# A change to a kernel

A Trainium2 kernel in raw Bass. Each change is traced through the code before it is run; then its result is given, and at the end why.

## The inputs

From the reference program:

~~~python
kernel_name = 'mk_prb_d2_jaxref_r8_e8c3ec'
~~~

The reference program's inputs, by name, type and shape:

~~~text
L0_attn_x: float32 [8, 512, 128]
L0_attn_W_qkv: float32 [384, 128]
L0_attn_W_o: float32 [128, 128]
L0_attn_log_gamma: float32 [16]
L0_ffn_Wqkv: float32 [6, 128, 3072]
L0_ffn_q_scale: float32 [6, 64]
L0_ffn_k_scale: float32 [6, 64]
L0_ffn_Wo: float32 [6, 1024, 128]
L0_ffn_ln_g: float32 [6, 128]
L0_ffn_ln_b: float32 [6, 128]
L0_ffn_W1: float32 [6, 128, 682]
L0_ffn_b1: float32 [6, 682]
L0_ffn_W2: float32 [6, 341, 128]
L0_ffn_b2: float32 [6, 128]
L1_attn_wq_w: float32 [128, 128]
L1_attn_wq_b: float32 [128]
L1_attn_wk_w: float32 [128, 128]
L1_attn_wk_b: float32 [128]
L1_attn_wv_w: float32 [128, 128]
L1_attn_wv_b: float32 [128]
L1_attn_wo_w: float32 [128, 128]
L1_attn_wo_b: float32 [128]
L1_ffn_W_fc: float32 [512, 128]
L1_ffn_ln_w: float32 [512]
L1_ffn_ln_b: float32 [512]
L1_ffn_W_proj: float32 [128, 512]
~~~

## The kernel

This version passes the check below. Parts that the changes do not touch are left out, as marked.

~~~python
import concourse.bass as bass
from concourse import mybir
from contextlib import ExitStack
import numpy as np
FP32 = mybir.dt.float32
BF16 = mybir.dt.bfloat16
F32R = mybir.dt.float32r
ALU = mybir.AluOpType
ACT = mybir.ActivationFunctionType
AX = mybir.AxisListType
D = 128
SEQS = 8
L = 512
TOK = SEQS * L
CH = 512
TILE = 128
TPS = L // TILE
# ... lines 18 to 22 left out
QUADS = HEADS * SLOT // 128
# ... lines 24 to 30 left out
HID = 341
# ... lines 32 to 42 left out
def layernorm_stage(nc, ps, sem, tag, src, dst, ones, eps, src2=None):
    with ExitStack() as c:
# ... lines 45 to 53 left out
        with nc.Block() as block:
            @block.tensor
            def _(pe):
                with pe.Fori(0, SEQS) as i:
                    if src2 is not None:
                        pe.wait_ge(summed, i + 1)
                    nc.tensor.matmul(ps[:, bass.ds(i * CH, CH)], ones[:, :], src(i),
                                     start=True, stop=True).then_inc(mean_done, 1)
                with pe.Fori(0, SEQS) as i:
                    pe.wait_ge(squared, i + 1)
                    nc.tensor.matmul(ps[:, bass.ds(i * CH, CH)], ones[:, :], sq[:, bass.ds(i * CH, CH)],
                                     start=True, stop=True).then_inc(var_done, 1)
            @block.vector
            def _(dve):
# ... lines 68 to 70 left out
                with dve.Fori(0, SEQS) as i:
                    dve.wait_ge(mean_done, i + 1)
                    nc.vector.tensor_tensor(dst(i), src(i), ps[:, bass.ds(i * CH, CH)],
# ... lines 74 to 82 left out
            def _(act):
# ... lines 84 to 86 left out
                with act.Fori(0, SEQS) as i:
                    act.wait_ge(var_done, i + 1)
                    nc.scalar.activation(sd[:, bass.ds(i * CH, CH)], ps[:, bass.ds(i * CH, CH)], ACT.Sqrt,
                                         bias=eps[:, 0:1]).then_inc(std_done, 1)
def retention_stage(nc, ps, sem, w, xn, xr, eps):
    with ExitStack() as c:
        def sb(name, shape, dt=FP32):
            return c.enter_context(nc.sbuf_tensor(f"ret_{name}", shape, dt))
# ... lines 95 to 111 left out
        at = sb("at", [128, 2, TPS, L])
# ... lines 113 to 123 left out
        proj_done = sem("ret_proj_done")
# ... lines 125 to 137 left out
        PQ = [ps[:, 0:CH], ps[:, CH:2 * CH]]
        PS = [ps[:, (2 + j) * CH:(3 + j) * CH] for j in range(TPS)]
        PY = ps[:, 6 * CH:7 * CH]
        PO = ps[:, 7 * CH:8 * CH]
        NQK = 2 * QUADS
        UNITS = NQK + 2 * TPS
        with nc.Block() as block:
# ... lines 145 to 154 left out
            def _(pool):
# ... lines 156 to 160 left out
                with pool.Fori(1, SEQS) as b:
                    pool.wait_ge(proj_done, b * UNITS)
                    nc.gpsimd.tensor_copy(xcur[:, :], xn(b)).then_inc(x_ready, 1)
            @block.tensor
            def _(pe):
# ... lines 166 to 172 left out
                def weigh(b, h):
# ... lines 174 to 176 left out
                    for j in range(TPS):
                        pe.wait_ge(weights_done, (b * HEADS + h) * TPS + (j + 1))
                        last = nc.tensor.matmul(PY[r:r + SLOT, j * TILE:L], vp[:, j, h * SLOT:(h + 1) * SLOT],
                                                at[:, h % 2, j, 0:L - j * TILE],
# ... lines 181 to 183 left out
                with pe.Fori(0, SEQS) as b:
                    pe.wait_ge(x_ready, b + 1)
                    for u in range(UNITS):
                        if u == 0:
                            pe.wait_ge(ksq_done, b * TPS)
                        elif u == 1:
                            pe.wait_ge(v_ready, b * TPS)
                        elif u < NQK + 2:
# ... lines 192 to 194 left out
                        if u < NQK:
                            g = u // 2
                            nc.tensor.matmul(PQ[u % 2], (wq, wk)[u % 2][:, g * 128:(g + 1) * 128], xcur[:, :],
                                             start=True, stop=True).then_inc(proj_done, 1)
                        else:
                            t = (u - NQK) // 2
                            rhs, n = ((wkc, 128), (wv, 512))[u % 2]
                            nc.tensor.matmul(PQ[u % 2][:, 0:n], xcur[:, t * TILE:(t + 1) * TILE], rhs[:, :],
                                             start=True, stop=True).then_inc(proj_done, 1)
# ... lines 204 to 217 left out
            def _(dve):
# ... lines 219 to 239 left out
                with dve.Fori(0, SEQS) as b:
                    for u in range(UNITS):
# ... lines 242 to 247 left out
                        elif u % 2 == 0:
# ... lines 249 to 251 left out
                        else:
                            dve.wait_ge(proj_done, b * UNITS + (u + 1))
# ... lines 254 to 261 left out
                    for h in range(HEADS):
                        for j in range(TPS):
# ... lines 264 to 268 left out
                            nc.vector.tensor_tensor(at[:, h % 2, j, 0:n], PS[j][:, o:o + n], decay[:, h, 0:n],
# ... lines 270 to 273 left out
            def _(act):
# ... lines 275 to 282 left out
                with act.Fori(0, SEQS) as b:
                    for u in range(NQK):
                        act.wait_ge(proj_done, b * UNITS + (u + 1))
                        nc.scalar.activation((qt, kt)[u % 2][:, u // 2, :], PQ[u % 2], ACT.Copy)
                        nc.scalar.activation(rest[:, u, :], PQ[u % 2], ACT.Copy,
                                             scale=split[:, u % 2, 1:2]).then_inc(qk_read, 1)
                    for t in range(TPS):
                        act.wait_ge(proj_done, b * UNITS + (NQK + 2 * t + 1))
# ... lines 291 to 294 left out
                    for g in range(QUADS):
                        act.wait_ge(y_done, b * HEADS + 4 * (g + 1))
                        nc.scalar.activation(yt[:, g, :], PY, ACT.Copy).then_inc(y_read, 1)
def softmax_stage(nc, ps, sem, w, xn, xr, ident):
    with ExitStack() as c:
        def sb(name, shape, dt=FP32):
            return c.enter_context(nc.sbuf_tensor(f"sm_{name}", shape, dt))
# ... lines 302 to 311 left out
        raw = sb("raw", [128, 2 * QUADS, L])
# ... lines 313 to 324 left out
        proj_done = sem("sm_proj_done")
# ... lines 326 to 342 left out
        PQ = [ps[:, 0:CH], ps[:, CH:2 * CH]]
        PS = [ps[:, (2 + j) * CH:(3 + j) * CH] for j in range(TPS)]
        PY = ps[:, 6 * CH:7 * CH]
        PO = ps[:, 7 * CH:8 * CH]
        UNITS = NP + TPS
        with nc.Block() as block:
# ... lines 349 to 356 left out
            def _(pool):
                nc.gpsimd.memset(nmax[:, :, :, :], 0.0).then_inc(nmax_zero, 1)
                nc.gpsimd.tensor_copy(xcur[:, :], xn(0)).then_inc(x_ready, 1)
                with pool.Fori(0, SEQS) as b:
                    for i in range(2 * QUADS):
                        pool.wait_ge(proj_read, b * UNITS + 2 * (i + 1))
                        nc.gpsimd.tensor_tensor(raw[:, i, :], raw[:, i, :], part[:, i, :],
                                                ALU.add).then_inc(rot_ready, 1)
                    pool.wait_ge(proj_done, b * UNITS + UNITS)
# ... lines 366 to 368 left out
            def _(pe):
                def maxima(b, g):
# ... lines 371 to 373 left out
                    elif g == 1:
# ... lines 375 to 418 left out
                with pe.Fori(0, SEQS) as b:
                    pe.wait_ge(x_ready, b + 1)
                    for u in range(UNITS):
                        pe.wait_ge(proj_read, b * UNITS + max(u - 1, 0))
                        if u < NP:
                            g, kind = (u // 2) % QUADS, 2 * (u // (2 * QUADS)) + u % 2
                            nc.tensor.matmul(PQ[u % 2], wp[:, kind, g * 128:(g + 1) * 128], xcur[:, :],
                                             start=True, stop=True).then_inc(proj_done, 1)
                        else:
                            t = u - NP
                            nc.tensor.matmul(PQ[u % 2], xcur[:, t * TILE:(t + 1) * TILE], wv[:, :],
                                             start=True, stop=True).then_inc(proj_done, 1)
# ... lines 431 to 449 left out
            def _(dve):
                dve.wait_ge(loaded, 144)
                dve.wait_ge(nmax_zero, 1)
                with dve.Fori(0, SEQS) as b:
# ... lines 454 to 458 left out
                    for u in range(UNITS):
                        dve.wait_ge(proj_done, b * UNITS + (u + 1))
                        if u < NP:
                            g, kind = (u // 2) % QUADS, 2 * (u // (2 * QUADS)) + u % 2
                            nc.vector.scalar_tensor_tensor((raw, part)[u % 2][:, u // 2, :], PQ[u % 2],
# ... lines 464 to 494 left out
            def _(act):
                act.wait_ge(loaded, 144)
                with act.Fori(0, SEQS) as b:
                    for i in range(2 * QUADS):
                        act.wait_ge(rot_ready, b * 2 * QUADS + (i + 1))
                        nc.scalar.activation(qk[:, i, :], raw[:, i, :], ACT.Copy)
                        nc.scalar.activation(part[:, i, :], raw[:, i, :], ACT.Copy,
                                             scale=split[:, i // QUADS, 1:2]).then_inc(hi_ready, 1)
                    for h in range(HEADS):
# ... lines 504 to 508 left out
                        if h % 4 == 3:
                            g = h // 4
                            act.wait_ge(y_done, b * HEADS + (h + 1))
                            nc.scalar.activation(yt[:, g, :], PY, ACT.Copy).then_inc(y_read, 1)
def transformer_stage(nc, ps, sem, w, xa, xb, ones, eps, ident):
    with ExitStack() as c:
        def sb(name, shape, dt=FP32):
            return c.enter_context(nc.sbuf_tensor(f"tr_{name}", shape, dt))
        NQKV = TPS * SEQS + 1
        UNITS = 8
        QKV0 = 3 * INNER
        wqkv = sb("wqkv", [128, QKV0])
        wo = sb("wo", [128, PAIRS, 128])
        w1 = sb("w1", [128, 2 * HID])
        w2 = sb("w2", [128, HT, 128])
        b1 = sb("b1", [128, 2 * HT])
        b2 = sb("b2", [128, 1])
        lng = sb("lng", [128, 1])
        lnb = sb("lnb", [128, 1])
        qks = sb("qks", [128, 2, DH])
        base = sb("base", [128, 4, TPS, DH])
        rope = sb("rope", [128, 4, TPS, DH])
        identb = sb("identb", [128, 128], BF16)
        mask = sb("mask", [128, 2, PAIRS * 2 * WIN], BF16)
        half = sb("half", [128, 2 * HEADS])
        xs = sb("xs", [128, 2, WIN + TILE])
        va = sb("va", [128, 2, INNER])
        vb = sb("vb", [128, 2, INNER])
        qm = sb("qm", [128, 2, 4, CH])
        raw = sb("raw", [128, 4, CH])
        sqr = sb("sqr", [128, 2, CH])
        ss = sb("ss", [128, 2 * HEADS])
        rn = sb("rn", [128, 2, 2 * HEADS])
        qt = sb("qt", [128, PAIRS, TILE])
        kt = sb("kt", [128, 2, PAIRS, WIN + TILE])
        mx = sb("mx", [128, 2, PAIRS])
        nb = sb("nb", [128, 2, PAIRS])
        pw = sb("pw", [128, HEADS + 1, 2 * WIN])
        rs = sb("rs", [128, HEADS])
        rr = sb("rr", [128, HEADS])
        pt = sb("pt", [128, HEADS, TILE])
        on = sb("on", [128, INNER])
        ot = sb("ot", [128, PAIRS, L])
        xf = sb("xf", [128, TOK])
        hb = sb("hb", [128, 2, HT, CH])
        fsq = ot[:, :, :].rearrange("p a b -> p (a b)")
        fsd = qm[:, :, :, :].rearrange("p a b c -> p (a b c)")
        const_loaded = sem("tr_const_loaded")
        pe_passed = sem("tr_pe_passed")
        dve_passed = sem("tr_dve_passed")
        pool_passed = sem("tr_pool_passed")
        attn_loaded = sem("tr_attn_loaded")
        mlp_loaded = sem("tr_mlp_loaded")
        init_done = sem("tr_init_done")
        scales_done = sem("tr_scales_done")
        xs_ready = sem("tr_xs_ready")
        proj_done = sem("tr_proj_done")
        v_copied = sem("tr_v_copied")
        rot_done = sem("tr_rot_done")
        raw_ready = sem("tr_raw_ready")
        ksq_done = sem("tr_ksq_done")
        qsq_done = sem("tr_qsq_done")
        ss_done = sem("tr_ss_done")
        pool_step = sem("tr_pool_step")
        q_ready = sem("tr_q_ready")
        norms_ready = sem("tr_norms_ready")
        k_ready = sem("tr_k_ready")
        turn_done = sem("tr_turn_done")
        turn_read = sem("tr_turn_read")
        kprev_done = sem("tr_kprev_done")
        scores_done = sem("tr_scores_done")
        max_done = sem("tr_max_done")
        bias_ready = sem("tr_bias_ready")
        exp_done = sem("tr_exp_done")
        again_done = sem("tr_again_done")
        pv_done = sem("tr_pv_done")
        rsum_done = sem("tr_rsum_done")
        on_ready = sem("tr_on_ready")
        wo_done = sem("tr_wo_done")
        xb_ready = sem("tr_xb_ready")
        xf_ready = sem("tr_xf_ready")
        mean_done = sem("tr_mean_done")
        centered = sem("tr_centered")
        squared = sem("tr_squared")
        var_done = sem("tr_var_done")
        std_done = sem("tr_std_done")
        rstd_done = sem("tr_rstd_done")
        normed = sem("tr_normed")
        xn_ready = sem("tr_xn_ready")
        hid_done = sem("tr_hid_done")
        gelu_done = sem("tr_gelu_done")
# ... lines 600 to 606 stand in the diff
        TURNS = 10
        LTURNS = TURNS * TPS * SEQS + 4
        MLPU = 2 * HT
        attn_weights = ((wqkv[:, :], "tr_wqkv"), (wo[:, :, :].rearrange("p a b -> p (a b)"), "tr_wo"))
        mlp_weights = ((w1[:, :], "tr_w1"), (w2[:, :, :].rearrange("p a b -> p (a b)"), "tr_w2"),
                       (b1[:, :], "tr_b1"), (b2[:, :], "tr_b2"), (lng[:, :], "tr_lng"), (lnb[:, :], "tr_lnb"))
        CONST_LOADS = 48
        ATTN_LOADS = 16 * (len(attn_weights) + 1)
        MLP_LOADS = 16 * len(mlp_weights)
        def tile_heads(ap):
            return ap.rearrange("p (h d) -> p h d", d=DH)
        with nc.Block() as block:
            @block.sync
            def _(sp):
                sp.dma_start(base[:, :, :, :], w["c_xpos"]).then_inc(const_loaded, 16)
                sp.dma_start(identb[:, :], w["c_identb"]).then_inc(const_loaded, 16)
                sp.dma_start(mask[:, :, :], w["c_mask"]).then_inc(const_loaded, 16)
                with sp.Fori(0, DEPTH) as l:
                    sp.wait_ge(xb_ready, l * 2 * SEQS)
                    for dst, name in attn_weights:
                        sp.dma_start(dst, w[name][bass.ds(l * 128, 128), :]).then_inc(attn_loaded, 16)
                    sp.dma_start(qks[:, :, :].rearrange("p a b -> p (a b)"),
                                 w["tr_qks"][bass.ds(l * 128, 128), :]).then_inc(attn_loaded, 16)
                    sp.wait_ge(xa_ready, l * SEQS)
                    for dst, name in mlp_weights:
                        sp.dma_start(dst, w[name][bass.ds(l * 128, 128), :]).then_inc(mlp_loaded, 16)
            @block.gpsimd
            def _(pool):
                def square_k(q, i):
                    pool.wait_ge(raw_ready, q * 4 + (i + 1))
                    if i == 0:
                        pool.wait_ge(ss_done, q * 2)
                    nc.gpsimd.tensor_tensor(sqr[:, i, :], raw[:, 2 + i, :], raw[:, 2 + i, :],
                                            ALU.mult).then_inc(ksq_done, 1)
                def inverse_norms(q, par, i):
                    cols = slice(HEADS, 2 * HEADS) if i == 0 else slice(0, HEADS)
                    pool.wait_ge(ss_done, q * 2 + (i + 1))
                    stand_alone(pool, pool_passed)
                    nc.gpsimd.tensor_scalar(ss[:, cols], ss[:, cols], 1e-24, None, ALU.max).then_inc(pool_step, 1)
                    pool.wait_ge(pool_step, q * 5 + (2 + 2 * i))
                    nc.gpsimd.tensor_tensor(rn[:, par, cols], ss[:, cols], half[:, cols],
                                            ALU.pow).then_inc(pool_step, 1)
                    pool.wait_ge(pool_step, q * 5 + (3 + 2 * i))
                def finish(q, par):
                    pool.wait_ge(rot_done, q * 4 + 2)
                    nc.gpsimd.tensor_tensor(qm[:, 0, 2:4, :], qm[:, 0, 2:4, :], qm[:, 1, 2:4, :],
                                            ALU.add).then_inc(pool_step, 1)
                    inverse_norms(q, par, 0)
                    k3 = qm[:, 0, 2:4, :].rearrange("p a (h d) -> p (a h) d", d=DH)
                    nc.gpsimd.tensor_tensor(k3, k3, rn[:, par, HEADS:].unsqueeze(2).broadcast_to([128, HEADS, DH]),
                                            ALU.mult).then_inc(k_ready, 1)
                    pool.wait_ge(rot_done, q * 4 + 4)
                    nc.gpsimd.tensor_tensor(qm[:, 0, 0:2, :], qm[:, 0, 0:2, :], qm[:, 1, 0:2, :],
                                            ALU.add).then_inc(q_ready, 1)
                    inverse_norms(q, par, 1)
                    stand_alone(pool, pool_passed)
                    nc.gpsimd.tensor_scalar(rn[:, par, 0:HEADS], rn[:, par, 0:HEADS], 8.0, None,
                                            ALU.mult).then_inc(norms_ready, 1)
                nc.gpsimd.memset(half[:, :], -0.5).then_inc(init_done, 1)
                nc.gpsimd.memset(kt[:, :, :, :], 0.0).then_inc(init_done, 1)
                pool.wait_ge(init_done, 2)
                with pool.Fori(0, DEPTH) as l:
                    pool.wait_ge(exp_done, l * (HEADS * TPS * SEQS))
                    square_k(l * NQKV, 0)
                    square_k(l * NQKV, 1)
                    finish(l * NQKV, 0)
                    with pool.Fori(0, SEQS) as b:
                        for p in range(TPS):
                            q = l * NQKV + b * TPS + (p + 1)
                            n = (l * SEQS + b) * TPS + p
                            square_k(q, 0)
                            pool.wait_ge(exp_done, n * HEADS + 1)
                            stand_alone(pool, pool_passed)
                            nc.gpsimd.tensor_copy(pw[:, HEADS, :], pw[:, 0, :]).then_inc(again_done, 1)
                            square_k(q, 1)
# ... lines 682 to 699 stand in the diff
                    else:
                        pe.wait_ge(turn_read, base + (k - 1))
                    return PT[k % 2]
                def turn_qk(q, base, first=False):
                    for k in range(4):
                        bank = PT[k % 2] if first and k < 2 else turn(base, k)
                        pe.wait_ge((k_ready, q_ready)[k // 2], q + 1)
                        for i in range(4):
                            last = nc.tensor.transpose(bank[:, i * 128:(i + 1) * 128],
                                                       qm[:, 0, (k + 2) % 4, i * 128:(i + 1) * 128], ident[:, :])
# ... lines 710 to 716 stand in the diff
                            q = l * NQKV + b * TPS + p
                            seq = l * SEQS + b
                            n = seq * TPS + p
                            par = p % 2
                            t0 = l * LTURNS + b * (TPS * TURNS) + (p * TURNS + 4)
                            pe.wait_ge(exp_done, n * HEADS)
                            pe.wait_ge(max_done, n * 2)
                            for e in range(2):
                                nc.tensor.matmul(PS[e], identb[:, :], mask[:, min(p, 1), :], start=True, stop=False,
                                                 skip_group_check=True)
                            pe.wait_ge(turn_read, t0 - 2 if p else t0)
                            pe.wait_ge(kprev_done, q + 1)
                            stand_alone(pe, pe_passed)
                            for hp in range(PAIRS):
                                for e in range(2):
                                    r = slice(64 * e, 64 * e + 64)
                                    for wi in range(WPT):
                                        last = nc.tensor.matmul(
                                            PS[e][wi * WIN:(wi + 1) * WIN, hp * 2 * WIN:(hp + 1) * 2 * WIN],
                                            qt[r, hp, wi * WIN:(wi + 1) * WIN],
# ... lines 737 to 743 stand in the diff
                                if k == 3:
                                    pe.wait_ge(again_done, n + 1)
                                for i in range(4):
                                    h = 4 * k + i
                                    last = nc.tensor.transpose(bank[:, i * 128:(i + 1) * 128],
                                                               pw[:, h:h + 2, :].rearrange("p a b -> p (a b)"),
# ... lines 750 to 756 stand in the diff
                                    stand_alone(pe, pe_passed)
                                    for h in range(8 * hh, 8 * hh + 8):
                                        for wi in (2 * up, 2 * up + 1):
                                            r = slice(64 * up, 64 * up + 64)
                                            last = nc.tensor.matmul(
                                                PV[hh][wi * WIN:(wi + 1) * WIN, (h % 8) * DH:(h % 8 + 1) * DH],
                                                pt[r, (h - up) % HEADS, wi * WIN:(wi + 1) * WIN],
                                                (vb, va)[wi % 2][r, par, h * DH:(h + 1) * DH], start=True, stop=True)
                                    if up:
                                        last.then_inc(pv_done, 1)
                            turn_qk(q + 1, t0 + 4)
                            for k in range(2):
                                bank = turn(t0, 8 + k)
                                pe.wait_ge(on_ready, n * 2 + (k + 1))
                                for i in range(4):
                                    a = (4 * k + i) * 128
                                    last = nc.tensor.transpose(bank[:, i * 128:(i + 1) * 128], on[:, a:a + 128],
                                                               ident[:, :])
                                last.then_inc(turn_done, 1)
                        for k in range(2):
                            pe.wait_ge(turn_read, l * LTURNS + b * (TPS * TURNS) + (TPS * TURNS + 4))
                            for hp in range(PAIRS):
                                last = nc.tensor.matmul(PT[k][:, 0:L // 2], wo[:, hp, :],
                                                        ot[:, hp, k * (L // 2):(k + 1) * (L // 2)],
                                                        start=(hp == 0), stop=(hp == PAIRS - 1))
                            last.then_inc(wo_done, 1)
                    with pe.Fori(0, SEQS) as i:
                        pe.wait_ge(xf_ready, l * SEQS + (i + 1))
                        nc.tensor.matmul(ps[:, bass.ds(i * CH, CH)], ones[:, :], xf[:, bass.ds(i * CH, CH)],
                                         start=True, stop=True).then_inc(mean_done, 1)
                    with pe.Fori(0, SEQS) as i:
                        pe.wait_ge(squared, l * SEQS + (i + 1))
                        nc.tensor.matmul(ps[:, bass.ds(i * CH, CH)], ones[:, :], fsq[:, bass.ds(i * CH, CH)],
                                         start=True, stop=True).then_inc(var_done, 1)
                    pe.wait_ge(mlp_loaded, (l + 1) * MLP_LOADS)
                    pe.wait_ge(std_done, (l + 1) * SEQS)
                    stand_alone(pe, pe_passed)
                    with pe.Fori(0, SEQS // 2) as i2:
                        for par in range(2):
                            i = i2 * 2 + par
                            ch = l * SEQS + i
                            pe.wait_ge(xn_ready, ch + 1)
                            for j in range(HT):
                                for kind in range(2):
                                    pe.wait_ge((gelu_done, hid_ready)[kind], ch * HT)
                                    at = (1 - kind) * HID + j * 128
                                    nc.tensor.matmul(ps[0:HW[j], (2 * j + kind) * CH:(2 * j + kind + 1) * CH],
                                                     w1[:, at:at + HW[j]], xf[:, bass.ds(i * CH, CH)],
                                                     start=True, stop=True).then_inc(hid_done, 1)
                            pe.wait_ge(xa_ready, ch - par)
                            for j in range(HT):
                                pe.wait_ge(hid_ready, ch * HT + (j + 1))
                                last = nc.tensor.matmul(PV[par], w2[0:HW[j], j, :], hb[0:HW[j], par, j, :],
                                                        start=(j == 0), stop=(j == HT - 1))
                            last.then_inc(mlp_done, 1)
            @block.vector
            def _(dve):
                def shift(par, b, t):
                    c0 = b * SEQP + (PAD + 1 + t * TILE - WIN)
                    nc.vector.tensor_copy(xs[0:64, par, :], xa[0:64, bass.ds(c0, WIN + TILE)]).then_inc(xs_ready, 1)
                    nc.vector.tensor_copy(xs[64:128, par, :],
                                          xa[64:128, bass.ds(c0 - 1, WIN + TILE)]).then_inc(xs_ready, 1)
# ... lines 819 to 825 stand in the diff
                    src = tile_heads(raw[:, u, :])
                    cos, sin = (rope[:, 2 * (u // 2) + s, p, :].unsqueeze(1) for s in range(2))
                    nc.vector.tensor_tensor(tile_heads(qm[:, 0, u, :]), src, cos.broadcast_to([128, 8, DH]), ALU.mult)
                    rot = tile_heads(qm[:, 1, u, :])
                    h = DH // 2
                    nc.vector.tensor_tensor(rot[:, :, 0:h], src[:, :, h:DH], sin[:, :, 0:h].broadcast_to([128, 8, h]),
                                            ALU.mult)
                    nc.vector.tensor_tensor(rot[:, :, h:DH], src[:, :, 0:h], sin[:, :, h:DH].broadcast_to([128, 8, h]),
                                            ALU.mult).then_inc(rot_done, 1)
                def sum_squares(q, i):
                    cols = slice(HEADS, 2 * HEADS) if i == 0 else slice(0, HEADS)
                    if i == 0:
                        dve.wait_ge(norms_ready, q)
                    dve.wait_ge((ksq_done, qsq_done)[i], q * 2 + 2)
                    nc.vector.tensor_reduce(ss[:, cols], sqr[:, :, :].rearrange("p a (h d) -> p (a h) d", d=DH),
                                            AX.X, ALU.add).then_inc(ss_done, 1)
                def take(q, par, p):
                    rotate(q, p, 0)
                    copy_v(q, par, 0)
                    rotate(q, p, 1)
                    copy_v(q, par, 1)
                    sum_squares(q, 0)
                    rotate(q, p, 2)
                    copy_v(q, par, 2)
                    copy_v(q, par, 3)
                    rotate(q, p, 3)
                dve.wait_ge(const_loaded, CONST_LOADS)
                with dve.Fori(0, DEPTH) as l:
                    dve.wait_ge(attn_loaded, (l + 1) * ATTN_LOADS)
                    h = DH // 2
                    for s in range(2):
                        row = qks[:, s, :].unsqueeze(1)
                        nc.vector.tensor_tensor(rope[:, 2 * s, :, :], base[:, 2 * s, :, :],
                                                row.broadcast_to([128, TPS, DH]), ALU.mult)
                        nc.vector.tensor_tensor(rope[:, 2 * s + 1, :, 0:h], base[:, 2 * s + 1, :, 0:h],
                                                row[:, :, h:DH].broadcast_to([128, TPS, h]), ALU.mult)
                        last = nc.vector.tensor_tensor(rope[:, 2 * s + 1, :, h:DH], base[:, 2 * s + 1, :, h:DH],
                                                       row[:, :, 0:h].broadcast_to([128, TPS, h]), ALU.mult)
                    last.then_inc(scales_done, 1)
                    dve.wait_ge(scales_done, l + 1)
                    dve.wait_ge(xa_ready, l * SEQS)
                    shift(0, 0, 0)
                    take(l * NQKV, 0, 0)
                    sum_squares(l * NQKV, 1)
                    with dve.Fori(0, SEQS) as b:
                        for p in range(TPS):
                            q = l * NQKV + b * TPS + p
                            seq = l * SEQS + b
                            n = seq * TPS + p
                            par = p % 2
                            dve.wait_ge(proj_done, q * UNITS)
                            shift(1 - par, b + (p + 1) // TPS, (p + 1) % TPS)
                            dve.wait_ge(scores_done, n + 1)
                            for e in range(2):
                                nc.vector.tensor_reduce(mx[:, e, :], PS[e].rearrange("p (h j) -> p h j", j=2 * WIN),
                                                        AX.X, ALU.max).then_inc(max_done, 1)
                            dve.wait_ge(max_done, n * 2 + 2)
                            dve.wait_ge(norms_ready, q + 1)
                            nc.vector.scalar_tensor_tensor(
                                nb[:, :, :], mx[:, :, :], -1.0,
                                rn[:, par, 0:HEADS].rearrange("p (h e) -> p e h", e=2), ALU.mult,
                                ALU.mult).then_inc(bias_ready, 1)
                            dve.wait_ge(pv_done, n * 2)
                            take(q + 1, 1 - par, (p + 1) % TPS)
                            dve.wait_ge(exp_done, n * HEADS + HEADS)
                            nc.vector.reciprocal(rr[:, :], rs[:, :]).then_inc(rsum_done, 1)
                            sum_squares(q + 1, 1)
                            dve.wait_ge(rsum_done, n + 1)
                            for hh in range(2):
                                dve.wait_ge(pv_done, n * 2 + (hh + 1))
                                nc.vector.tensor_tensor(
                                    tile_heads(on[:, hh * CH:(hh + 1) * CH]), tile_heads(PV[hh]),
                                    rr[:, hh * 8:(hh + 1) * 8].unsqueeze(2).broadcast_to([128, 8, DH]),
                                    ALU.mult).then_inc(on_ready, 1)
                        for k in range(2):
                            dve.wait_ge(wo_done, (l * SEQS + b) * 2 + (k + 1))
                            cols = bass.ds(b * SEQP + (PAD + 1 + k * (L // 2)), L // 2)
                            nc.vector.tensor_tensor(xb[:, cols], PT[k][:, 0:L // 2], xa[:, cols],
                                                    ALU.add).then_inc(xb_ready, 1)
                    dve.wait_ge(xb_ready, (l + 1) * 2 * SEQS)
                    stand_alone(dve, dve_passed)
                    with dve.Fori(0, SEQS) as i:
                        nc.vector.tensor_copy(xf[0:64, bass.ds(i * CH, CH)], xb[0:64, bass.ds(i * SEQP + (PAD + 1), L)])
                        nc.vector.tensor_copy(xf[64:128, bass.ds(i * CH, CH)],
                                              xb[64:128, bass.ds(i * SEQP + PAD, L)]).then_inc(xf_ready, 1)
                    with dve.Fori(0, SEQS) as i:
                        dve.wait_ge(mean_done, l * SEQS + (i + 1))
                        x = xf[:, bass.ds(i * CH, CH)]
                        nc.vector.tensor_tensor(x, x, ps[:, bass.ds(i * CH, CH)], ALU.subtract).then_inc(centered, 1)
                    with dve.Fori(0, SEQS) as i:
                        dve.wait_ge(std_done, l * SEQS + (i + 1))
                        s = fsd[:, bass.ds(i * CH, CH)]
                        nc.vector.reciprocal(s, s).then_inc(rstd_done, 1)
                    with dve.Fori(0, SEQS) as i:
                        dve.wait_ge(rstd_done, l * SEQS + (i + 1))
                        x = xf[:, bass.ds(i * CH, CH)]
                        nc.vector.tensor_tensor(x, x, fsd[:, bass.ds(i * CH, CH)], ALU.mult).then_inc(normed, 1)
                    with dve.Fori(0, SEQS // 2) as i2:
                        for par in range(2):
                            i = i2 * 2 + par
                            ch = l * SEQS + i
                            for j in range(HT):
                                dve.wait_ge(hid_done, ch * MLPU + (2 * j + 2))
                                dve.wait_ge(gelu_done, ch * HT + (j + 1))
                                o = hb[0:HW[j], par, j, :]
                                nc.vector.scalar_tensor_tensor(o, ps[0:HW[j], (2 * j + 1) * CH:(2 * j + 2) * CH],
                                                               b1[0:HW[j], j:j + 1], o, ALU.add,
                                                               ALU.mult).then_inc(hid_ready, 1)
                            dve.wait_ge(mlp_done, ch + 1)
                            cols = bass.ds(i * SEQP + (PAD + 1), L)
                            nc.vector.scalar_tensor_tensor(xa[:, cols], PV[par], b2[:, 0:1], xb[:, cols], ALU.add,
                                                           ALU.add).then_inc(xa_ready, 1)
            @block.scalar
            def _(act):
                def take_raw(q, i):
                    if i == 0:
# ... lines 942 to 948 stand in the diff
                        act.wait_ge(raw_ready, q * 4 + (i + 3))
                        nc.scalar.activation(sqr[:, i, :], raw[:, i, :], ACT.Square).then_inc(qsq_done, 1)
                def read_qk(par, base):
                    nc.scalar.activation(kt[:, par, :, 0:WIN], kt[:, 1 - par, :, TILE:WIN + TILE],
                                         ACT.Copy).then_inc(kprev_done, 1)
                    for k in range(4):
                        act.wait_ge(turn_done, base + (k + 1))
                        src = PT[k % 2].rearrange("p (i t) -> p i t", t=TILE)
                        o = 4 * (k % 2)
                        dst = kt[:, par, o:o + 4, WIN:WIN + TILE] if k < 2 else qt[:, o:o + 4, :]
                        nc.scalar.activation(dst, src, ACT.Copy).then_inc(turn_read, 1)
                act.wait_ge(init_done, 2)
                with act.Fori(0, DEPTH) as l:
                    for u in range(4):
                        take_raw(l * NQKV, u)
                    square_q(l * NQKV)
                    read_qk(0, l * LTURNS)
                    with act.Fori(0, SEQS) as b:
                        for p in range(TPS):
                            q = l * NQKV + b * TPS + p
                            seq = l * SEQS + b
                            n = seq * TPS + p
                            par = p % 2
                            t0 = l * LTURNS + b * (TPS * TURNS) + (p * TURNS + 4)
                            take_raw(q + 1, 0)
                            act.wait_ge(bias_ready, n + 1)
                            for j in range(4):
                                for hd in range(4 * j, 4 * j + 4):
                                    e, hp = hd % 2, hd // 2
                                    nc.scalar.activation(pw[:, hd, :], PS[e][:, hp * 2 * WIN:(hp + 1) * 2 * WIN],
                                                         ACT.Exp, bias=nb[:, e, hp:hp + 1],
                                                         scale=rn[:, par, hd:hd + 1],
                                                         accum_out=rs[:, hd:hd + 1]).then_inc(exp_done, 1)
                                if j < 3:
                                    take_raw(q + 1, j + 1)
                            for k in range(4):
                                act.wait_ge(turn_done, t0 + (k + 1))
                                nc.scalar.activation(pt[:, 4 * k:4 * k + 4, :],
                                                     PT[k % 2].rearrange("p (i t) -> p i t", t=TILE),
                                                     ACT.Copy).then_inc(turn_read, 1)
                            square_q(q + 1)
                            read_qk(1 - par, t0 + 4)
                            for k in range(2):
                                act.wait_ge(turn_done, t0 + (k + 9))
                                nc.scalar.activation(ot[:, 4 * k:4 * k + 4, p * TILE:(p + 1) * TILE],
                                                     PT[k % 2].rearrange("p (i t) -> p i t", t=TILE),
                                                     ACT.Copy).then_inc(turn_read, 1)
                    with act.Fori(0, SEQS) as i:
                        act.wait_ge(centered, l * SEQS + (i + 1))
                        nc.scalar.activation(fsq[:, bass.ds(i * CH, CH)], xf[:, bass.ds(i * CH, CH)],
                                             ACT.Square).then_inc(squared, 1)
                    with act.Fori(0, SEQS) as i:
                        act.wait_ge(var_done, l * SEQS + (i + 1))
                        nc.scalar.activation(fsd[:, bass.ds(i * CH, CH)], ps[:, bass.ds(i * CH, CH)], ACT.Sqrt,
                                             bias=eps[:, 0:1]).then_inc(std_done, 1)
                    act.wait_ge(mlp_loaded, (l + 1) * MLP_LOADS)
                    with act.Fori(0, SEQS) as i:
                        act.wait_ge(normed, l * SEQS + (i + 1))
                        x = xf[:, bass.ds(i * CH, CH)]
                        nc.scalar.activation(x, x, ACT.Identity, bias=lnb[:, 0:1], scale=lng[:, 0:1]).then_inc(xn_ready, 1)
                    with act.Fori(0, SEQS // 2) as i2:
                        for par in range(2):
                            ch = l * SEQS + (i2 * 2 + par)
                            for j in range(HT):
                                act.wait_ge(hid_done, ch * MLPU + (2 * j + 1))
                                if j == 0:
                                    act.wait_ge(mlp_done, ch - par)
                                nc.scalar.activation(hb[0:HW[j], par, j, :], ps[0:HW[j], 2 * j * CH:(2 * j + 1) * CH],
                                                     ACT.Gelu, bias=b1[0:HW[j], HT + j:HT + j + 1]).then_inc(gelu_done, 1)
def mlp_stage(nc, ps, sem, w, xn, xr, xcat, ones4, eps):
    with ExitStack() as c:
        def sb(name, shape, dt=FP32):
            return c.enter_context(nc.sbuf_tensor(f"ml_{name}", shape, dt))
        wf = sb("wf", [128, MLP])
        wp = sb("wp", [128, MT, 128])
        neg = sb("neg", [128, MLP])
        lnw = sb("lnw", [128, MT])
        lnb = sb("lnb", [128, MT])
        asum = sb("asum", [128, 2])
        ga = sb("ga", [128, 4])
# ... lines 1029 to 1050 left out
        def bank(k):
            return ps[:, k * CH:(k + 1) * CH]
# ... lines 1053 to 1150 left out
def program(nc, w, out):
    ctx = ExitStack()
    with ctx:
        def sem(name):
            return ctx.enter_context(nc.semaphore(name))
        def sb(name, shape, dt=FP32):
            return ctx.enter_context(nc.sbuf_tensor(name, shape, dt))
# ... lines 1158 to 1164 left out
        ps = ctx.enter_context(nc.psum_tensor("ps", [128, 8 * CH], FP32))
# ... lines 1166 to 1185 left out
        layernorm_stage(nc, ps, sem, "a", plain, padded(xa), ones, eps)
        retention_stage(nc, ps, sem, w, padded(xa), plain, eps)
        transformer_stage(nc, ps, sem, w, xa, xb, ones, eps, ident)
        layernorm_stage(nc, ps, sem, "b", plain, padded(xb), ones, eps, src2=padded(xa))
        softmax_stage(nc, ps, sem, w, padded(xb), plain, ident)
        mlp_stage(nc, ps, sem, w, padded(xb), plain, out, ones4, eps)
# ... lines 1192 to 1297 left out
~~~

## The check

Each version is built for the chip and then run in the instruction-level simulator with its race detector on. The run must end, and the outputs must be finite and agree with the reference within bounds. A version can fail by a data race, a semaphore race, a deadlock, NaN or inf, wrong values, a read of memory that it has not written, or a refusal by the build. The simulator fills memory that was never written with NaN and refuses most reads of bytes that still belong to an earlier tile.

## Change 1, to the kernel above

~~~diff
--- before.py
+++ after.py
@@ -600,7 +600,7 @@
         hid_ready = sem("tr_hid_ready")
         mlp_done = sem("tr_mlp_done")
         xa_ready = sem("tr_xa_ready")
-        P2 = [ps[:, 0:CH], ps[:, CH:2 * CH]]
+        PK = [ps[:, 0:CH], ps[:, CH:2 * CH]]
         PT = [ps[:, 2 * CH:3 * CH], ps[:, 3 * CH:4 * CH]]
         PS = [ps[:, 4 * CH:5 * CH], ps[:, 5 * CH:6 * CH]]
         PV = [ps[:, 6 * CH:7 * CH], ps[:, 7 * CH:8 * CH]]
@@ -682,18 +682,21 @@
                             finish(q, (p + 1) % 2)
             @block.tensor
             def _(pe):
-                def project(q, par):
+                def project(q, par, outputs):
                     pe.wait_ge(xs_ready, q * 2 + 2)
                     for u in range(UNITS):
+                        i = u % 2
                         if u == 0:
-                            pe.wait_ge(v_copied, q * 4)
-                        elif u in (2, 3, 6, 7):
-                            pe.wait_ge(raw_ready, q * 4 + (u - 1 if u < 4 else u - 3))
-                        elif u >= 4:
-                            pe.wait_ge(v_copied, q * 4 + (u - 3))
+                            pe.wait_ge(raw_ready, q * 4)
+                        elif u == 2:
+                            pe.wait_ge(on_ready, outputs)
+                        elif 4 <= u < 6:
+                            pe.wait_ge(raw_ready, q * 4 + (i + 1))
+                        elif u >= 6:
+                            pe.wait_ge(v_copied, q * 4 + (i + 1))
                         lhs = xs[:, par, 0:TILE] if u >= 6 else xs[:, par, WIN:WIN + TILE]
                         at = (1, 2, 0, 2)[u // 2] * INNER + (u % 2) * CH
-                        nc.tensor.matmul(P2[u % 2], lhs, wqkv[:, at:at + CH], start=True, stop=True).then_inc(proj_done, 1)
+                        nc.tensor.matmul((PK, PV)[u // 2 % 2][i], lhs, wqkv[:, at:at + CH], start=True, stop=True).then_inc(proj_done, 1)
                 def turn(base, k, after_wo=False):
                     if after_wo is not False:
                         pe.wait_ge(xb_ready, after_wo)
@@ -710,7 +713,7 @@
                         last.then_inc(turn_done, 1)
                 with pe.Fori(0, DEPTH) as l:
                     pe.wait_ge(attn_loaded, (l + 1) * ATTN_LOADS)
-                    project(l * NQKV, 0)
+                    project(l * NQKV, 0, l * (2 * TPS * SEQS))
                     turn_qk(l * NQKV, l * LTURNS, first=True)
                     with pe.Fori(0, SEQS) as b:
                         for p in range(TPS):
@@ -737,7 +740,7 @@
                                             kt[r, par, hp, wi * WIN:(wi + 2) * WIN],
                                             start=False, stop=(hp == PAIRS - 1), skip_group_check=True)
                             last.then_inc(scores_done, 1)
-                            project(q + 1, 1 - par)
+                            project(q + 1, 1 - par, n * 2)
                             for k in range(4):
                                 bank = turn(t0, k, seq * 2 if p == 0 and k < 2 else False)
                                 pe.wait_ge(exp_done, n * HEADS + min(4 * (k + 1) + 1, HEADS))
@@ -750,7 +753,7 @@
                                                                ident[:, :])
                                 last.then_inc(turn_done, 1)
                             pe.wait_ge(on_ready, n * 2)
-                            pe.wait_ge(v_copied, q * 4 + 4)
+                            pe.wait_ge(v_copied, q * 4 + 8)
                             for up in range(2):
                                 for hh in range(2):
                                     pe.wait_ge(turn_read, t0 + (4 if up else 2 + 2 * hh))
@@ -819,7 +822,7 @@
                 def copy_v(q, par, i):
                     dve.wait_ge(proj_done, q * UNITS + (3, 4, 7, 8)[i])
                     nc.vector.tensor_copy((va, vb)[i // 2][:, par, (i % 2) * CH:(i % 2 + 1) * CH],
-                                          P2[i % 2]).then_inc(v_copied, 1)
+                                          PV[i % 2]).then_inc(v_copied, 1)
                 def rotate(q, p, i):
                     u = (2, 3, 0, 1)[i]
                     dve.wait_ge(raw_ready, q * 4 + (i + 1))
@@ -942,7 +945,7 @@
                         act.wait_ge(rot_done, q * 4)
                         act.wait_ge(ksq_done, q * 2)
                     act.wait_ge(proj_done, q * UNITS + (1, 2, 5, 6)[i])
-                    nc.scalar.activation(raw[:, (2, 3, 0, 1)[i], :], P2[i % 2], ACT.Copy).then_inc(raw_ready, 1)
+                    nc.scalar.activation(raw[:, (2, 3, 0, 1)[i], :], PK[i % 2], ACT.Copy).then_inc(raw_ready, 1)
                 def square_q(q):
                     act.wait_ge(ss_done, q * 2 + 1)
                     for i in range(2):
~~~

### Trace

1. The hunks in order.
 - Line 600: `P2` (banks 0 and 1) becomes `PK`, same bytes. `PV` stays banks 6 and 7.
 - Line 682: `project` gains `outputs`. Units alternate in pairs between `PK` and `PV`, and the waits change to `raw_ready`, `on_ready`, `raw_ready`, `v_copied`.
 - Line 710: the layer's first call passes `l * (2 * TPS * SEQS)`.
 - Line 737: the tile call passes `n * 2`.
 - Line 750: the wait before the attention output matmuls rises from `q * 4 + 4` to `q * 4 + 8` on `v_copied`.
 - Line 819: `copy_v` reads `PV[i % 2]`.
 - Line 942: `take_raw` reads `PK[i % 2]`.

2. Names and unit mapping. `P2` was used in `project`, `copy_v` and `take_raw`; all three are changed, and every other printed line of the stage uses `PT`, `PS`, `PV` or `ps`. With `(PK, PV)[u // 2 % 2][i]`, u=0,1 go to banks 0,1; u=2,3 to 6,7; u=4,5 to 0,1; u=6,7 to 6,7. The weight columns `(1, 2, 0, 2)[u // 2]` make these K, V, Q, V. `take_raw` waits for counts `(1, 2, 5, 6)`, which are units 0,1,4,5 in `PK`. `copy_v` waits for `(3, 4, 7, 8)`, which are units 2,3,6,7 in `PV`. Each reader finds its own data. The outputs are 512 fp32 columns, one bank each.

3. Reuse of `PK`. Could unit 4 overwrite K before ScalarE has read it? Unit 4 waits `raw_ready >= 4q+1` and unit 5 waits `4q+2`; those increments sit on the Copies out of `PK[0]` and `PK[1]`. Units 0 and 1 of the next projection follow `raw_ready >= 4q`, which counts all four Copies of every earlier projection. While ScalarE reads bank 0, TensorE may write bank 1; the Trainium skill's PSUM page makes collisions a matter of the same bank and quadrant, so this pair is clean.

4. Reuse of `PV` inside one projection. Unit 6 waits `v_copied >= 4q+1` and unit 7 waits `4q+2`, the copies out of banks 6 and 7. These are closed by the increments on `copy_v(q, par, 0)` and `copy_v(q, par, 1)`.

5. Middle tile, for example l=0, n=5, q=5. `project(6, ..., 10)`: unit 2 waits `on_ready >= 10`, two increments for each of tiles 0 to 4. So both halves of tile 4's output have been read from `PV` by VectorE. Unit 3 follows in the same stream and inherits it. The V copies of projection 5 were in `take(5)`, issued in tile 4 before those `on_ready` instructions. Tile 5's output matmuls then wait `v_copied >= 5*4+8 = 28`, which is all four copies for projections 0 to 6. The bank holds nothing needed when `PV[hh]` is overwritten. The old count 24 would have left projection 6's V live there; the new count covers it.

6. First tile, n=0, q=0. `project(1, 1, 0)` has `on_ready >= 0`, which is met at once. Is projection 0's second V pair, units 6 and 7 in `PV`, already copied when unit 2 of projection 1 writes? `v_copied` is not waited for there. The printed route is `pe.wait_ge(xs_ready, q * 2 + 2)` with q=1, value 4. Increments 3 and 4 come from the second `shift`, issued by VectorE inside tile 0 after all of `take(0, 0, 0)` and `sum_squares(0, 1)`. That alone rests on VectorE order. The queue is strict FIFO there, and the Trainium skill's VectorE page says an unheld op may start before the previous one has finished, so does the later increment really cover the earlier PSUM read?

7. More lies on that route. After `copy_v(0, 0, 3)` come three instructions of `rotate(0, 0, 3)`, whose last increments `rot_done` to 4. The pool's `finish` waits for that, then increments `q_ready`, and TensorE's `turn_qk(0, ...)` waits `q_ready >= 1` before even the scores. `sum_squares(0, 1)` waits on `qsq_done`, and the max reductions and `xs_ready` come later still. The copy only has to have finished *reading* `PV`; a streaming engine that takes instructions in FIFO order has consumed that input before later instructions complete. The caveat about unheld ops concerns stale reads of earlier writes, not an earlier read lagging behind several later completions. The passing retention stage's pair of Copies from `PQ`, with one increment on the second, relies on the same ordering. No race remains here.

8. Layer edges. The last tile, n=31, q=31, projects q+1=32, and its V is copied before that tile's output matmuls by `v_copied >= 132 = 33*4`. Layer 1 starts with q=33: unit 0 waits `raw_ready >= 132`, exactly 33 projections; unit 2 waits `on_ready >= 64`, exactly 32 tiles by two. Meanwhile the MLP has used banks 0 to 7. `xs_ready >= 68` comes after VectorE's `dve.wait_ge(xa_ready, l * SEQS)`, the last reader of `PV` in the MLP. The gelu and gate reads of banks 0 to 5 precede it through `gelu_done`, `hid_ready` and `mlp_done`. The mean matmuls over all banks follow `xf_ready`, issued after the final tile's VectorE reads, whose `rotate` calls also waited for all ScalarE `raw` copies.

9. Does the stronger wait make a cycle? TensorE holds the output matmuls of tile n until `take(q+1)` has made its fourth copy. VectorE enters that `take` on `pv_done >= 2n`, the previous tile's matmuls. Inside, `rotate` 0 to 2 need ScalarE `take_raw(q+1, 0..2)`; those need units 0, 1 and 4, all issued by TensorE earlier. ScalarE's exponentials between them need `bias_ready`, made by VectorE before `take`. `sum_squares(q+1, 0)` needs `norms_ready >= q+1`, from the pool's previous `finish`, and `ksq_done`, which needs `raw_ready` and one `exp_done` of tile n. None of these waits for tile n's `pv_done` or `turn_done`.

10. Does `project` block itself? Unit 6 needs copy 0, which needs units 0 and 2. Unit 7 needs copy 1, which needs units 1 and 3. Unit 4 needs `raw` copy 0 and unit 5 copy 1, after exponentials 0 to 3. For unit 2, `on_ready >= 2n` is incremented at the end of VectorE's tile n-1, whose needs are `pv_done`, `exp_done` and `qsq_done` of that tile; ScalarE's `square_q` there precedes its `read_qk`. The prologue is the same with zero counts: ScalarE copies, VectorE rotates and copies, and the pool squares K.

11. V operand buffers. `copy_v(q+1, 1-par, ...)` writes the half that tile n-1 read; `dve.wait_ge(pv_done, n * 2)` orders it. Tile n reads `par`, left untouched. Every new wait's semaphore has a single incrementing engine: `raw_ready` ScalarE, `v_copied` and `on_ready` VectorE. No increment from elsewhere can meet a threshold early.

12. Weighing. Mapping, counts at layer boundaries and dependencies all close. The riskiest new access is unit 2 of the second projection of a layer writing `PV[0]` under a vacuous `on_ready` wait; `pe.wait_ge(xs_ready, q * 2 + 2)`, together with the `q_ready` chain, closes it. The forecast is that the version passes.

Verdict before the run: it passes the check (chance of passing: 90 in 100).

### Result

The version passed the check.

## Why change 1 passed

A near version failed with a data race:

~~~text
PsumBankConflict: PSUM bank conflict (core 0): PE WRITE(ps) and the earlier DVE READ(ps) both use PSUM bank 6, partitions 0-31, and nothing orders them: the earlier instruction is DVE instruction #764 and engine PE is only synchronized with DVE instructions through #759.
Prior Instruction I-3382 : DVE TensorCopy wait:S[tr_proj_done]>=R[DVE_tmp_3379] out=[dt.float32@tr_vb_set+1024:[[2048, 128], [1, 512]]] in=[dt.float32@ps_set+3072:[[4096, 128], [1, 512]]]  update:S[tr_v_copied]++1
[cut]
~~~

From that version to this one:

~~~diff
--- before.py
+++ after.py
@@ -754,5 +754,5 @@
                                 last.then_inc(turn_done, 1)
                             pe.wait_ge(on_ready, n * 2)
-                            pe.wait_ge(v_copied, q * 4 + 4)
+                            pe.wait_ge(v_copied, q * 4 + 8)
                             for up in range(2):
                                 for hh in range(2):
~~~

The output matmuls and the V projections now share `PV`, banks 6 and 7. The place most easily broken is the first output matmul of a tile, `PV[hh][wi * WIN:(wi + 1) * WIN, ...]`, after units 6 and 7 of `project(q + 1, 1 - par, n * 2)` have left V there. `pe.wait_ge(v_copied, q * 4 + 8)` keeps it right: 4(q+2) counts all four copies of projections 0 to q+1.

The near version waited for `q * 4 + 4`, which stops at projection q. The message's read, `tr_vb_set+1024` from `ps_set+3072`, is `copy_v` with par 1 and i = 2, out of bank 6. Inside `project`, unit 7 waits only for copy 1. In `take`, copy 1 is followed by one reduce, three rotate instructions and then copy 2: five apart, as #759 and #764 are. The writer is likely the matmul with hh, up and wi all 0, on partitions 0-31.

The deciding rule comes from the message and the Trainium skill's PSUM page: two engines on one bank and quadrant need an order. Before the change the projections used `P2`, banks 0 and 1, so output matmuls did not touch the V copies' banks.

The trace in hindsight. Step 5 decided it: for q = 5 the new wait is 28 = 7 × 4, covering projections 0 to 6, while 24 leaves projection 6 uncovered, the hole the near version's message shows. The sums of step 8 recount: 31 × 4 + 8 = 132, 33 × 2 + 2 = 68, 32 × 2 = 64.

Step 7 closes the first tile partly by inferring that a later VectorE completion covers an earlier PSUM read. The result shows that the checker accepts that order; the chip was not run. Steps 9 and 10 found no cycle, and the run ended. The trace named no second fault.

To carry over. When a change moves a producer into PSUM banks that another matmul group writes, recount the wait before that group so that it covers the last read of the newest data in those banks, not only the operands the group consumes.
